# A change to a kernel

A Trainium2 kernel in raw Bass. Each change is traced through the code before it is run; then its result is given, and at the end why.

## The inputs

The reference program's inputs, by name, type and shape:

~~~text
L0_attn_x: float32 [4, 1024, 128]
L0_attn_norm_w: float32 [128]
L0_attn_norm_b: float32 [128]
L0_attn_W_in: float32 [256, 128]
L0_attn_b_in: float32 [256]
L0_attn_A: float32 [256, 16]
L0_attn_B_ssm: float32 [256, 16]
L0_attn_C_ssm: float32 [256, 16]
L0_attn_W_out: float32 [128, 256]
L0_attn_b_out: float32 [128]
L0_ffn_in_proj_w: float32 [384, 128]
L0_ffn_in_proj_b: float32 [384]
L0_ffn_out_proj_w: float32 [128, 128]
L0_ffn_out_proj_b: float32 [128]
L0_ffn_ln1_g: float32 [128]
L0_ffn_ln1_b: float32 [128]
L0_ffn_ln2_g: float32 [128]
L0_ffn_ln2_b: float32 [128]
L0_ffn_w_group: float32 [128, 4]
L0_ffn_b_group: float32 [4]
L0_ffn_w_expert: float32 [4, 128, 2]
L0_ffn_b_expert: float32 [4, 2]
L0_ffn_w1: float32 [8, 128, 256]
L0_ffn_b1: float32 [8, 256]
L0_ffn_w2: float32 [8, 256, 128]
L0_ffn_b2: float32 [8, 128]
L1_attn_W_kv_down: float32 [128, 128]
L1_attn_W_k_up: float32 [128, 128]
L1_attn_W_v_up: float32 [128, 128]
L1_attn_W_q: float32 [128, 128]
L1_attn_W_q_rope: float32 [128, 32]
L1_attn_W_k_rope: float32 [128, 32]
L1_attn_W_o: float32 [128, 128]
L1_ffn_ln1_w: float32 [128]
L1_ffn_ln1_b: float32 [128]
L1_ffn_w_qkv: float32 [128, 384]
L1_ffn_w_proj: float32 [128, 128]
L1_ffn_ln2_w: float32 [128]
L1_ffn_ln2_b: float32 [128]
L1_ffn_gate_w: float32 [128, 8]
L1_ffn_gate_b: float32 [8]
L1_ffn_w1: float32 [8, 128, 512]
L1_ffn_w2: float32 [8, 512, 128]
~~~

## The kernel

This version passes the check below. Parts that the changes do not touch are left out, as marked.

~~~python
from collections import namedtuple
from contextlib import ExitStack
import numpy as np
import concourse.bass as bass
from concourse import mybir
F32 = mybir.dt.float32
BF16 = mybir.dt.bfloat16
I32 = mybir.dt.int32
ACT = mybir.ActivationFunctionType
ALU = mybir.AluOpType
AX = mybir.AxisListType
B, S, D = 4, 1024, 128
NT = 32
H, HD = 16, 8
UNITS = B * H
PAIRS = UNITS // 2
NPB = 8
EPS = 1e-5
NEG = -1.0e30
AHEAD = 3
ETILES, GROUP = 15, 3
EGROUPS = ETILES // GROUP
SLOTS = 128 * ETILES
WXN, XS, HTN = 3, 3, 3
LEAD = 26
SIDE, PACE, AV_US = 2, 0.5, 1.0
Step = namedtuple("Step", "kind a banks n more")
class Gate:
    def __init__(self, e):
        self.e, self.met = e, {}
    def wait_ge(self, sem, n):
        if n > self.met.get(id(sem), 0):
            self.e.wait_ge(sem, n)
            self.met[id(sem)] = n
COST = {
    "ln_stats": (("DVE", 1.15),), "ln_rate": (("DVE", 1.25), ("POOL", 2.0)), "ln_out": (("POOL", 3.2),),
    "turned": (("PE", 1.1), ("ACT", 0.7)), "qk": (("PE", 0.95),), "qk_out": (("ACT", 1.35),),
    "qk_parts": (("POOL", 3.1), ("SP", 2.0), ("DMA", 2.3)), "rope": (("PE", 0.95),), "rope_mul": (("DVE", 0.7),),
    "rope_out": (("DVE", 0.7), ("ACT", 0.7)), "rope_parts": (("POOL", 3.1), ("SP", 3.8), ("DMA", 2.3)),
    "v": (("PE", 1.1),), "v_out": (("ACT", 1.2),), "max_cut": (("POOL", 1.0),),
    "send": (("PE", 0.25), ("ACT", 0.3), ("SP", 0.7), ("DMA", 2.2)), "os": (("ACT", 0.6),),
    "spread": (("SP", 3.2), ("DMA", 2.2)), "rate_in": (("SP", 0.7), ("DMA", 2.5)), "rate": (("DVE", 1.0),),
    "rate_out": (("SP", 0.7), ("DMA", 2.5)), "rate_back": (("SP", 0.7), ("DMA", 5.5)), "scale": (("POOL", 1.4),),
    "proj": (("PE", 1.1),), "proj_out": (("DVE", 1.2),), "affine": (("POOL", 4.8),), "after0": (("POOL", 7.1),),
    "residual": (("POOL", 2.4),), "logits": (("PE", 0.9), ("DVE", 0.3)), "first": (("DVE", 1.4),),
    "gate0": (("DVE", 1.6), ("ACT", 1.0)), "gate0_end": (("DVE", 1.7),), "gate1": (("DVE", 0.25),),
    "rank": (("PE", 0.9), ("DVE", 1.4)), "place": (("DVE", 1.1),), "whose": (("DVE", 1.1),),
    "scatter": (("POOL", 2.0), ("DMA", 3.5)), "wload": (("POOL", 1.0), ("DMA", 5.0)), "xload": (("SP", 0.7), ("DMA", 4.5)),
    "xturn": (("PE", 0.85), ("ACT", 0.7)), "up": (("PE", 1.1), ("ACT", 0.75)), "down": (("PE", 1.1), ("DVE", 0.3)),
    "ystore": (("SP", 0.7), ("DMA", 3.0)), "collect": (("POOL", 2.0), ("DMA", 4.0)), "add_moe": (("DVE", 2.6),),
    "store": (("DVE", 0.7), ("SP", 0.7)), "fetch": (("SP", 1.4), ("DMA", 3.0)),
}
LATER = 1.0e9
class Order:
    def __init__(self):
        self.steps, self.number, self.step_of = [], {}, {}
        self.uses, self.base = [0] * 8, 4
        self.total = {}
        self.at = {k: 0.0 for k in ("PE", "ACT", "DVE", "POOL", "SP")}
        self.free, self.end = [0.0] * 8, {}
    def do(self, kind, *a, banks=(), after=0.0, frees=True, **more):
        n = self.number.get(kind, 0) + 1
        self.number[kind] = n
        s = Step(kind, a, tuple(banks), n, more)
        self.steps.append(s)
        self.step_of[(kind,) + a] = s
        t = after
        for i, (engine, us) in enumerate(COST.get(kind, ())):
            t = max([t] + [self.free[k] for k, _ in banks if self.free[k] < LATER] if engine == "PE" else [t])
            t = self.spend(engine, t, us)
            if engine != "PE" and (i == 0 or COST[kind][i - 1][0] == "PE"):
                for k, _ in banks:
                    self.free[k] = t
        if not frees:
            for k, _ in banks:
                self.free[k] = LATER
        self.end[(kind,) + a] = t
        return t
    def spend(self, engine, t, us):
        if engine in self.at:
            t = self.at[engine] = max(self.at[engine], t + 0.1) + us
            return t
        return t + us
    def nth(self, kind, *a):
        return self.step_of[(kind,) + a].n
    def bank(self, k):
        self.uses[k] += 1
        return k, self.uses[k]
    def ring(self):
        return sorted(range(self.base, self.base + 3), key=lambda k: self.free[k])
    def misc(self, i=0):
        k = self.ring()[i]
        if self.free[k] >= LATER:
            raise RuntimeError("no bank")
        return self.bank(k)
    def holds(self):
        return any(self.free[k] >= LATER for k in range(self.base, self.base + 3))
    def count(self, name, by):
        self.total[name] = self.total.get(name, 0) + by
        return self.total[name]
class Layer:
    def __init__(self, number):
        self.number, self.causal = number, number == 1
        if self.causal:
            self.mains = [(kt, hh, qh, max(0, 128 * kt - 512 * qh)) for kt in range(8) for hh in range(2)
                          for qh in range(kt // 4, 2)]
            self.q_at, self.k_at = (slice(0, 3, 2), slice(1, 4, 2), slice(4, 5)), (slice(2, 4), slice(1, 5, 3), slice(0, 1))
            self.slots, self.scale = 6, 1.0 / float(np.sqrt(40.0))
        else:
            self.mains = [(kt, hh, qh, 0) for kt in range(8) for hh in (1, 0) for qh in range(2)]
            self.q_at, self.k_at = (slice(3, 6), slice(0, 2), slice(2, 3)), (slice(1, 4), slice(0, 5, 4), slice(5, 6))
            self.slots, self.scale = 16, 1.0 / float(np.sqrt(8.0))
        self.n2 = len(self.mains)
        self.tiles = self.n2 * PAIRS
    def slot(self, u):
        return u % 6 if self.causal else (u + 4 * self.number) % 16
LAYERS = [Layer(i) for i in range(3)]
def user_before(L, u):
    ly = LAYERS[L]
    if u >= ly.slots:
        return L, u - ly.slots
    s = ly.slot(u)
    if L == 0 or (L == 1 and s < 2):
        return None
    if L == 1:
        return 0, max(v for v in range(UNITS) if LAYERS[0].slot(v) // 4 + 2 == s)
    return 1, max(v for v in range(UNITS) if LAYERS[1].slot(v) == 2 + s // 4)
def order_of_work():
    P = Order()
# ... lines 130 to 132 left out
    def run(g):
        for _ in g:
            pass
    def chained(gens):
        gens, live = list(gens), []
        while gens or live:
            if gens:
                live.append(gens.pop(0))
            for _ in range(AHEAD):
                for g in list(live):
                    if next(g, live) is live:
                        live.remove(g)
                    yield 0.0
    def take(name):
        while name in locks:
            yield None
        locks.add(name)
    def ln(site, b, t=0.0):
        for half in range(2):
            t = P.do("ln_stats", site, b, half, after=t)
            yield t
        t = P.do("ln_rate", site, b, after=t)
        yield t
        for half in range(2):
            t = P.do("ln_out", site, b, half, after=t)
            yield t
    def turned(site, b, t=0.0):
        for i in range(2):
            t1 = P.do("turned", site, b, i, banks=(P.misc(),), after=t)
            yield t1 if i else t
    def ssm_in(b):
        yield from ln("s1", b)
        yield from ln("s2", b)
        yield 0.0
        yield from turned("s2", b)
    def next_scratch():
        mo["scratch"] = 1 - mo["scratch"]
        return mo["scratch"]
    def parts(kind, L, b, c, which, rows, copies, s, t):
        scratch_user[s] = ((b, s, P.count(("parts", b, s), 16 * copies)),)
        return P.do(kind + "_parts", L, b, c, which, slot=s, rows=rows, after=t)
    def qkv(L, b, t=0.0):
        ly = LAYERS[L]
# ... lines 176 to 205 left out
    def norm_qkv(L, b, t=0.0):
# ... lines 207 to 218 left out
    def project(site, b):
        L = int(site[1])
# ... lines 221 to 233 left out
    def dispatch(M, b, t):
        yield t
        k = P.misc()
        t = P.do("rank", M, b, banks=(k,), after=t, frees=False)
        yield t
        t = P.do("place", M, b, banks=(k,), after=t)
        yield t
        t = P.do("whose", M, b, after=t)
        for i in range(4):
            yield t - 0.5
            P.do("scatter", M, b, i, total=P.count(("scatter", b), 32), after=t)
    def experts(M, b):
        first = mo["tile"]
# ... lines 247 to 249 left out
        def xload(q, t=0.0):
            if q < EGROUPS:
                k = (first // GROUP + q) % XS
                here["x", q] = P.do("xload", M, b, q, slot=k, total=P.count(("xload", k), 16), after=t)
        def wload(j):
            if j < ETILES:
                k = j if last and j >= WXN else (first + j) % WXN
                t = here["down", j - WXN] if j >= WXN and not last else 0.0
                here["w", j] = P.do("wload", M, b, j, slot=k, total=P.count(("wload", k), 16), after=t)
        def up(j):
            here["up", j] = P.do("up", M, b, j, banks=(P.misc(),))
        def down(j):
            here["down", j] = P.do("down", M, b, j, banks=(P.misc(),))
            freed.append(j)
            if j % GROUP == GROUP - 1:
                k = P.step_of["xload", M, b, j // GROUP].more["slot"]
                t = P.do("ystore", M, b, j // GROUP, total=P.count(("ystore", k), 16), after=here["down", j])
                here["y", j // GROUP] = t
                xload(j // GROUP + 2, t)
        def xturn(q):
            if q < EGROUPS:
                here["turned", q] = P.do("xturn", M, b, q, banks=(P.misc(),), after=here["x", q])
# ... lines 272 to 313 left out
    def collect(M, b):
        t = max(P.end["ystore", M, b, q] for q in range(EGROUPS))
        for i in range(4):
            t1 = P.do("collect", M, b, i, total=P.count(("collect", b), 32), stored=[P.total["ystore", k] for k in range(XS)],
                      after=t)
            yield t1 - 4.0 if i < 3 else t1
# ... lines 320 to 342 left out
    def between(b):
        yield from take(b % 2)
        yield from project("p1", b)
        yield from norm_qkv(2, b, P.end["proj_out", "p1", b, 2 * b + 1])
# ... lines 347 to 366 left out
    def one_step(w):
        w[0] = next(w[2], LATER)
        holder[:] = [w] if P.holds() else []
        if w[0] == LATER:
            work.remove(w)
            ended.add(w[1])
    def beside(now):
        for w in holder or work[:SIDE]:
            if w[0] is None:
                one_step(w)
            if w in work and w[0] is not None and w[0] <= now:
                one_step(w)
                return True
        return False
    def finish(key):
        while key not in ended:
            beside(min(w[0] for w in holder or work[:SIDE] if w[0] is not None))
    main_bank, max_bank, tile_end, unit_end, sent, av_end = {}, {}, {}, {}, {}, {}
    units = [(ly.number, u + hh, qt) for ly in LAYERS for u in range(0, UNITS, 2) for qt in range(8) for hh in range(2)]
    halves = [(ly.number, t) for ly in LAYERS for t in range(0, ly.tiles, 2)]
    heads = [(ly.number, u) for ly in LAYERS for u in range(UNITS)]
    groups = [(ly.number, q) for ly in LAYERS for q in range(ly.tiles // 4)]
    thirds, take_units = 0, []
    for h in range(-LEAD, len(halves)):
        n = -(thirds // 3)
        thirds += 4 if h >= 0 and LAYERS[halves[h][0]].causal else 3
        n += thirds // 3
        take_units.append(units[thirds // 3 - n:thirds // 3])
    pair_end = {(L, t // LAYERS[L].n2): h for h, (L, t) in enumerate(halves)}
    to_fetch, to_cut, to_send, to_av, to_spread = list(heads), [], [], list(groups), []
    def fetch():
        L, u = to_fetch[0]
        ly = LAYERS[L]
        if u % H == 0:
            finish(("qkv", L, u // H))
        before = user_before(L, u)
        if before is not None:
            lb = LAYERS[before[0]]
            before = main_bank[before[0], lb.n2 * (before[1] // 2 + 1) - 1]
        n = 2 + 2 * (u < ly.slots) if not ly.causal else (8 if u % H < ly.slots else 4) + (u < ly.slots)
        P.do("fetch", L, u, before=before, total=P.count(("slot", ly.slot(u)), 16 * n),
             zero=P.count("zero", 1) if ly.causal and u >= ly.slots else 0)
        to_fetch.pop(0)
    def may_fetch(now):
        if not to_fetch:
            return False
        L, u = to_fetch[0]
        before = user_before(L, u)
        if u % H == 0 and ("qkv", L, u // H) not in ended:
            return False
        if before is not None:
            last = (before[0], LAYERS[before[0]].n2 * (before[1] // 2 + 1) - 1)
            if last not in tile_end or tile_end[last] > now:
                return False
        return True
    def cut():
        L, u = to_cut.pop(0)
        t = P.do("max_cut", L, u, bank=max_bank[L, u, 7], after=unit_end[L, u, 7])
        to_send.append((t, L, u))
    def send():
        t, L, u = to_send.pop(0)
        sent[L, u] = P.do("send", L, u, banks=(P.misc(),), total=P.count(("sent", u % 4), 16), after=t)
    def spread():
        t, L, pr = to_spread.pop(0)
        b = pr // 8
        if pr % 8 == 0 and (L, b) > (0, 1):
            finish(("W", L, b - 2) if b >= 2 else ("W", L - 1, b + 2))
        P.do("spread", L, pr, total=P.count(("spread", pr % 2), 80), after=t)
        if pr % 8 == 7:
            work.append([P.end["spread", L, pr], ("qkv", L + 1, b), (ffn0, between, ffn1)[L](b)])
    def av():
        L, gg = to_av.pop(0)
        per = LAYERS[L].n2 // 4
        t = max(tile_end[L, 4 * gg + i] for i in range(4))
        last = gg % per == per - 1
        bank = P.bank(3) if gg % per == 0 else P.step_of["av", L, gg - 1].banks[0]
        P.do("av", L, gg, banks=(bank,), done=0 if last else P.count("av", 1))
        if gg % per == 0:
            t = max(t, P.free[3])
        av_end[L, gg] = P.spend("PE", t, AV_US)
        if last:
            P.do("os", L, gg // per, banks=(bank,), after=av_end[L, gg])
            to_spread.append((P.end["os", L, gg // per], L, gg // per))
    def score(h):
        mains, us, L = (), [], None
        if 0 <= h < len(halves):
            L, t = halves[h]
            mains = [(t + i, P.bank(k)) for i, k in enumerate(P.ring()[0:2])]
            main_bank.update(((L, t), k) for t, k in mains)
        for a in take_units[h + LEAD]:
            k = 4 + 2 * (P.count("unit", 1) % 2)
            max_bank[a] = P.bank(k)
            us.append((a, max_bank[a]))
        P.do("score", h, L=L, mains=mains, units=us)
        pe = P.at["PE"]
        for i in range(2):
            for t, (k, _) in mains[i:i + 1]:
                ly = LAYERS[L]
                kt, hh, qh, c0 = ly.mains[t % ly.n2]
                if kt == 0:
                    pe = max(pe, sent[L, 2 * (t // ly.n2) + hh])
                pe = max(pe, P.free[k]) + (0.22 if not ly.causal else 0.3 + (512 - c0) / 2400)
                before = tile_group(L, t, NPB)
                ready = max(pe, av_end[before] if before is not None else 0.0)
                P.free[k] = tile_end[L, t] = P.spend("ACT", ready, 0.07 + (512 - c0) / 970)
            for (Lu, u, qt), (k, _) in us:
                n = 128 * (qt + 1) if LAYERS[Lu].causal else 1024
                pe = max(pe, P.free[k]) if i == 0 else pe
                pe += n / 4800 if LAYERS[Lu].causal else 0.02 if mains else 0.22
                if i == 1:
                    P.free[k] = unit_end[Lu, u, qt] = P.spend("DVE", pe, 0.15 + n / 950)
                    if qt == 7:
                        to_cut.append((Lu, u))
        P.at["PE"] = pe
    def tile_group(L, t, back):
        if t >= back:
            return L, (t - back) // 4
        return (L - 1, (LAYERS[L - 1].tiles + t - back) // 4) if L else None
    def can_score(h):
        t = [sorted(P.free[k] for k in range(3))[1]] if 0 <= h < len(halves) else [0.0]
        n = P.total.get("unit", 0)
        t += [P.free[4 + 2 * ((n + 1 + i) % 2)] for i, _ in enumerate(take_units[h + LEAD][:2])]
        return max(t)
    P.do("begin")
    run(chained(ssm_in(b) for b in range(B)))
# ... lines 492 to 499 left out
    P.base = 0
    P.free = [P.at["PE"]] * 8
# ... lines 502 to 539 left out
    P.main_bank = main_bank
    return P
M0, E0, M1 = 96, 104, 61
def build(nc, ins, out):
    P = order_of_work()
    steps, step_of = P.steps, P.step_of
    with ExitStack() as ctx:
        def sb(name, shape, dt=F32):
            return ctx.enter_context(nc.sbuf_tensor(name, shape, dt))
        def sem(name):
            return ctx.enter_context(nc.semaphore(name))
        X = sb("X", [128, NT, 128])
        Z = sb("Z", [128, NT, 128])
        W = sb("W", [128, 16, 128])
        ZT = sb("ZT", [128, 2048])
        VP = sb("VP", [128, NT, 168])
        PB = sb("PB", [128, NPB, 512])
        OS = sb("OS", [128, 2, 512])
        WT = sb("WT", [128, 2440])
        RK = sb("RK", [128, 12288])
        SC = sb("SC", [128, 2, 1280])
        YR = sb("YR", [64, 512])
        RP = sb("RP", [64, 2048])
        WX = sb("WX", [128, WXN, 1024])
        XSB = sb("XSB", [128, XS, 128 * GROUP])
        XT = sb("XT", [128, 2, 128 * GROUP])
        HT = sb("HT", [128, HTN, 512])
        identf = sb("identf", [128, 128])
        identb = sb("identb", [128, 128], BF16)
        maskb = sb("maskb", [128, 256], BF16)
# ... lines 570 to 576 left out
        halves = sb("halves", [128, 8])
# ... lines 578 to 582 left out
        OHB = sb("OHB", [128, 64], BF16)
        IX = sb("IX", [128, 8], I32)
        WI = sb("WI", [128, ETILES], I32)
        gb = sb("gb", [128, 20])
        DC = sb("DC", [128, 128])
        idx = sb("idx", [128, 8])
        rk = sb("rk", [128, 24])
        bank = [ctx.enter_context(nc.psum_tensor(f"bank{i}", [128, 512], F32))[:, :] for i in range(4)]
        unit = [ctx.enter_context(nc.psum_tensor(f"unit{i}", [128, 1024], F32)) for i in range(2)]
        bank += [unit[i // 2][:, 512 * (i % 2):512 * (i % 2) + 512] for i in range(4)]
        QD = nc.dram_tensor("q_parts", (B, 6, 128, 1024), BF16, kind="Internal").ap()
        KD = nc.dram_tensor("k_parts", (B, 6, 128, 1024), BF16, kind="Internal").ap()
        RQD = nc.dram_tensor("rq_parts", (B, 5, 32, 1024), BF16, kind="Internal").ap()
        XSD = [nc.dram_tensor("x_sorted%d" % b, (SLOTS, 128), F32, kind="Internal").ap() for b in range(B)]
        YSD = [nc.dram_tensor("y_sorted%d" % b, (SLOTS, 128), F32, kind="Internal").ap() for b in range(B)]
        DEN = nc.dram_tensor("sums", (B, 16, 1024), F32, kind="Internal").ap()
        REC = nc.dram_tensor("rates", (B, 16, 1024), F32, kind="Internal").ap()
        RKD = nc.dram_tensor("rk_parts", (B, 5, 32, 1024), BF16, kind="Internal").ap()
# ... lines 601 to 612 left out
        spread_sem = [sem("spread%d" % k) for k in range(2)]
# ... lines 614 to 624 left out
        VH = VP[:, :, 0:144].rearrange("p t (h c) -> p t h c", c=9)
        WL = WT[:, 576:1920]
        WF = WL[:, 896:1216]
        rp = (WL[:, 1216:1280], WL[:, 1280:1344])
        ZS, WS = RK[:, 0:4096], RK[:, 5632:9728].rearrange("p (t d) -> p t d", d=128)
# ... lines 630 to 641 left out
        LN_OF = {"s1": (X, Z), "s2": (Z, WS), "n0": (X, Z), "g0": (Z, Z), "a0": (Z, Z), "n1": (X, Z), "m2": (X, Z),
                 "n2": (Z, W), "g1": (Z, W)}
        TURN_OF = {"s2": (WS, 0), "n0": (Z, None), "g0": (Z, None), "n1": (Z, None),
                   "n2": (W, 24), "g1": (W, 26)}
        W2 = WT[:, 1920:2440]
        W_QKV = ((WT[:, 0:128], WT[:, 128:256], WT[:, 256:384]), (WL[:, 448:576], WF[:, 0:128], WF[:, 128:256]),
                 (W2[:, 0:128], W2[:, 128:256], W2[:, 256:384]))
        B_QK = ((cols[:, 4:5], cols[:, 5:6]), (cols[:, 6:7], cols[:, 6:7]), (cols[:, 6:7], cols[:, 6:7]))
        def slot(L, u, k, r0=0, r1=128):
            s, r = LAYERS[L].slot(u), 0
            o = 2048 * s + 512 * k
            if not LAYERS[L].causal:
                o, r = 4096 + 1024 * (s // 2) + 512 * k, 64 * (s % 2)
            return RK[r + r0:r + r1, o:o + 512].bitcast(BF16)
        def scratch(s, rows):
            return (SC[0:rows, s, 0:512], SC[0:rows, s, 512:1024].bitcast(BF16), SC[0:rows, s, 1024:1280].bitcast(BF16))
        def weights(k):
            return WX[:, k, :] if k < WXN else RK[:, 1024 * (k - WXN):1024 * (k - WXN) + 1024]
        def expert(s):
            nf, wx = (2, 4)[s.a[0]], weights(s.more["slot"])
            return (wx[:, 0:128 * nf], wx[:, 128 * nf:256 * nf], wx[:, 512:514], wx[:, 514:642])
        def toks(t, b):
            return t[:, 8 * (b % 2):8 * (b % 2) + 8, :] if t is W else t[:, 8 * b:8 * b + 8, :]
        def by_vector(site, b):
            return site in ("s1", "s2") or (site, b) in (("n0", 0), ("g1", B - 1))
        def heads_of(b):
            return toks(W, b).rearrange("p a b -> p (a b)")
        def rates_of(b):
            return ZT[:, 1024 * (b % 2):1024 * (b % 2) + 1024]
        def turned_cols(t, n=1):
            return ZT[:, 128 * (t % 16):128 * (t % 16) + 128 * n]
        def g3(i, k):
            return gs[:, i, 0:8 * k].rearrange("p (t k) -> p t k", k=k)
        def g1(i):
            return gs[:, i, 0:8]
        def wide(ap, k, n=8):
            return ap.unsqueeze(2).broadcast_to((128, n, k))
        def taken(g, uses):
            for k, n in uses:
                g.wait_ge(bank_free[k], n)
        def filled(g, uses):
            for k, n in uses:
                g.wait_ge(bank_full[k], n)
        def open_banks(g, uses):
            for k, n in uses:
                g.wait_ge(bank_free[k], n - 1)
        def av_ended(g, L, t):
            s = step_of["av", L, t // 4]
            if s.more["done"]:
                g.wait_ge(av_done, s.more["done"])
            else:
                filled(g, s.banks)
        def loaded(g, *names):
            for n in names:
                g.wait_ge(ld[n], 16)
        def after_w(g, L, b):
            if b >= 2 or L:
                site, v = L if b >= 2 else L - 1, b - 2 if b >= 2 else b + 2
                if site == 0:
                    g.wait_ge(moe_added, P.nth("add_moe", v))
                elif site == 1:
                    filled(g, step_of["turned", "n2", v, 1].banks)
                else:
                    g.wait_ge(stored, P.nth("store", v, 2 * v + 1))
        def sorted_t(M, b, j):
            x = step_of["xturn", M, b, j // GROUP]
            return XT[:, x.n % 2, 128 * (j % GROUP):128 * (j % GROUP) + 128]
        def prob(L, t):
            return PB[:, t % NPB, :]
        def tile_before(L, t, back):
            return (L, t - back) if t >= back else (L - 1, LAYERS[L - 1].tiles + t - back) if L else None
        def tensor(e):
            g = Gate(e)
            def main(L, t, use):
                ly, (k, n) = LAYERS[L], use
                kt, hh, qh, c0 = ly.mains[t % ly.n2]
                u = 2 * (t // ly.n2) + hh
                qs, ks = slice(512 * qh + c0, 512 * qh + 512), slice(128 * kt, 128 * kt + 128)
                diag = ly.causal and kt // 4 == qh
                if kt == 0:
                    g.wait_ge(sent_sem[u % 4], step_of["send", L, u].more["total"])
                g.wait_ge(bank_free[k], n - 1)
                if ly.causal:
                    e.matmul(bank[k][:, c0:512], slot(L, u, 1)[:, ks], slot(L, u, 0)[:, qs], start=True, stop=False)
                    p = e.matmul(bank[k][:, c0:512], slot(L, u, 3)[:, ks], slot(L, u, 2)[:, qs], start=False, stop=not diag)
                else:
                    p = e.matmul(bank[k][:, :], slot(L, u, 1, 0, 64)[:, ks], slot(L, u, 0, 0, 64)[:, qs], start=True, stop=True)
                if diag:
                    p = e.matmul(bank[k][:, c0:c0 + 128], identb[:, :], maskb[:, 128:256], start=False, stop=True)
                p.then_inc(bank_full[k], 1)
            def maximum(v, i, use):
                (L, u, qt), (k, n) = v, use
                ly, rows = LAYERS[L], 128 if LAYERS[L].causal else M1
                end = 128 * (qt + 1) if ly.causal else 1024
                c0, c1 = 512 * i, min(512 * i + 512, end)
                if c0 >= end:
                    return
                if qt == 0 and i == 0:
                    f = step_of["fetch", L, u].more
                    g.wait_ge(slot_sem[ly.slot(u)], f["total"])
                    g.wait_ge(zeroed, f["zero"])
                    loaded(g, "idb", "mask")
                if i == 0:
                    g.wait_ge(bank_free[k + 1], P.uses[k + 1])
                    g.wait_ge(bank_free[k], n - 1)
                diag = ly.causal and c1 == end
                p = e.matmul(unit[k // 2 - 2][:, c0:c1], slot(L, u, 0, 0, rows)[:, 128 * qt:128 * qt + 128],
                             slot(L, u, 1, 0, rows)[:, c0:c1], start=True, stop=not diag)
                if diag:
                    p = e.matmul(unit[k // 2 - 2][:, c1 - 128:c1], identb[:, :], maskb[:, 0:128], start=False, stop=True)
                if c1 == end:
                    p.then_inc(bank_full[k], 1)
            for s in steps:
# ... lines 755 to 768 left out
                elif kind == "ssm":
# ... lines 770 to 779 left out
                    p.then_inc(bank_full[k1], 1)
                    g.wait_ge(bank_free[k2], n2 - 1)
                    for i, rep in enumerate((a_rep, b_rep)):
                        for c in range(2):
# ... lines 784 to 806 left out
                elif kind == "fold":
                    (k, n), = s.banks
                    loaded(g, "w_l1")
                    g.wait_ge(bank_free[k], n - 1)
                    e.matmul(bank[k][:, 0:320], WL[:, 0:128], WL[:, 128:448], start=True, stop=True).then_inc(bank_full[k], 1)
                elif kind == "qk":
                    L, b, c, which = a
# ... lines 814 to 818 left out
                    g.wait_ge(bank_free[k], n - 1)
                    e.matmul(bank[k][:, :], W_QKV[L][which], turned_cols(4 * c, 4), start=True, stop=True).then_inc(bank_full[k], 1)
                elif kind == "rope":
                    L, b, c, i = a
                    (k, n), = s.banks
                    g.wait_ge(rope_w, 1)
                    g.wait_ge(bank_free[k], n - 1)
                    e.matmul(bank[k][0:64, :], rp[i], turned_cols(4 * c, 4), start=True, stop=True).then_inc(bank_full[k], 1)
                elif kind == "v":
                    L, b, c = a
# ... lines 829 to 834 left out
                elif kind == "score":
                    for i in range(2):
                        if s.a[0] % 2 == 0:
                            for t, use in s.more["mains"][i:i + 1]:
                                main(s.more["L"], t, use)
                            for v, use in s.more["units"]:
                                maximum(v, i, use)
                        else:
                            for v, use in s.more["units"]:
                                maximum(v, i, use)
                            for t, use in s.more["mains"][i:i + 1]:
                                main(s.more["L"], t, use)
                elif kind == "send":
# ... lines 848 to 851 left out
                    g.wait_ge(bank_free[k], n - 1)
                    e.transpose(bank[k][0:24, 0:64].bitcast(BF16), pts[:, 0:24], identb[:, :]).then_inc(bank_full[k], 1)
                elif kind == "av":
                    L, q = a
                    ly = LAYERS[L]
                    (k, n), = s.banks
                    g.wait_ge(pool_init, 1)
                    pr = 4 * q // ly.n2
                    taken(g, step_of["v_out", L, pr // 8, 2 * (pr // 8) + 1].banks)
                    taken(g, [P.main_bank[L, 4 * q + 3]])
                    g.wait_ge(bank_free[k], n - 1)
                    for t in range(4 * q, 4 * q + 4):
                        kt, hh, qh, c0 = ly.mains[t % ly.n2]
                        h, j = 2 * (pr % 8) + hh, 2 * hh + qh
                        p = e.matmul(bank[k][32 * j:32 * j + 32, c0:512], VP[:, 8 * (pr // 8) + kt, 9 * h:9 * h + 32],
                                     prob(L, t)[:, c0:512], start=(kt == 0), stop=(kt == (3 + 4 * qh if ly.causal else 7)))
                    p.then_inc(av_done if s.more["done"] else bank_full[k], 1)
                elif kind == "proj":
                    site, b, c = a
                    (k, n), = s.banks
                    wo = {"p0": WT[:, 384:512], "p1": WL[:, 640:768], "p2": W2[:, 384:512]}[site]
                    loaded(g, {"p0": "w_l0", "p1": "w_l1", "p2": "w_l2"}[site])
                    g.wait_ge(scaled, P.nth("scale", int(site[1]), b, c % 2))
                    g.wait_ge(bank_free[k], n - 1)
                    for j in range(4):
                        t = 4 * (c % 2) + j
                        p = e.matmul(bank[k][:, 128 * j:128 * j + 128], heads_of(b)[:, 128 * t:128 * t + 128], wo, start=True, stop=True)
                    p.then_inc(bank_full[k], 1)
                elif kind == "logits":
# ... lines 881 to 886 left out
                    for j in range(8):
                        p = e.matmul(bank[k][:, wd * j:wd * j + wd], turned_cols(8 * b + j), (WT, W2)[M][:, 512:512 + wd],
                                     start=True, stop=True)
                    p.then_inc(bank_full[k], 1)
                elif kind == "rank":
# ... lines 892 to 898 left out
                    for t in range(1, 8):
                        e.matmul(bank[k][:, 8 * t:64], ones, oh[:, 0:64 - 8 * t], start=False, stop=(t == 7))
                    e.matmul(bank[k][:, 64:128], ones, oh, start=True, stop=True).then_inc(bank_full[k], 1)
                elif kind == "xturn":
                    M, b, q = a
                    (k, n), = s.banks
                    x = step_of["xload", M, b, q].more
                    g.wait_ge(xloaded[x["slot"]], x["total"])
                    g.wait_ge(bank_free[k], n - 1)
                    for j in range(GROUP):
                        p = e.transpose(bank[k][:, 128 * j:128 * j + 128], XSB[:, x["slot"], 128 * j:128 * j + 128], identf[:, :])
                    p.then_inc(bank_full[k], 1)
                elif kind == "up":
                    M, b, j = a
                    (k, n), = s.banks
                    w = step_of["wload", M, b, j]
                    g.wait_ge(wloaded[w.more["slot"]], w.more["total"])
                    taken(g, step_of["xturn", M, b, j // GROUP].banks)
                    g.wait_ge(bank_free[k], n - 1)
# ... lines 918 to 931 left out
        def scalar(e):
            g = Gate(e)
            for s in steps:
# ... lines 935 to 996 left out
                elif kind == "send":
                    L, u = a
                    (k, n), = s.banks
                    g.wait_ge(sent_sem[u % 4], s.more["total"] - 16)
                    g.wait_ge(bank_full[k], n)
                    e.activation(nms[:, u % 4, :], bank[k][0:24, 0:64].bitcast(BF16), ACT.Copy).then_inc(bank_free[k], 1)
                elif kind == "score":
                    for t, (k, n) in s.more["mains"]:
                        L = s.more["L"]
# ... lines 1006 to 1009 left out
                        g.wait_ge(bank_full[k], n)
                        e.activation(prob(L, t)[:, c0:512], bank[k][:, c0:512], ACT.Exp, scale=LAYERS[L].scale).then_inc(bank_free[k], 1)
                elif kind == "os":
                    L, pr = a
                    (k, n), = s.banks
                    if pr >= 2 or L:
                        before = step_of["spread", L if pr >= 2 else L - 1, pr - 2 if pr >= 2 else PAIRS + pr - 2]
                        g.wait_ge(spread_sem[pr % 2], before.more["total"])
                    g.wait_ge(bank_full[k], n)
                    e.activation(OS[:, pr % 2, :], bank[k][:, :], ACT.Copy).then_inc(bank_free[k], 1)
                elif kind == "gate0":
                    b, = a
# ... lines 1022 to 1035 left out
                elif kind == "up":
# ... lines 1037 to 1043 left out
                    if M == 0:
                        g.wait_ge(wloaded[w.more["slot"]], w.more["total"])
                        e.activation(o[:, 0:128], bank[k][:, 0:128], ACT.Relu, bias=expert(w)[2][:, 0:1])
                        e.activation(o[:, 128:256], bank[k][:, 128:256], ACT.Relu, bias=expert(w)[2][:, 1:2]).then_inc(bank_free[k], 1)
                    else:
                        e.activation(o, bank[k][:, :], ACT.Gelu_apprx_tanh).then_inc(bank_free[k], 1)
        def vector(e):
            g = Gate(e)
            seq = [0]
            def tick(p):
                seq[0] += 1
                p.then_inc(v_seq, 1)
            def behind():
                g.wait_ge(v_seq, seq[0])
            for s in steps:
# ... lines 1059 to 1061 left out
                elif kind == "ln_stats":
# ... lines 1063 to 1077 left out
                    else:
                        g.wait_ge(ln_done, P.nth("ln_out", {"s2": "s1", "n2": "m2"}[site], b, 1))
                    for t in range(8 * b + 4 * half, 8 * b + 4 * half + 4):
                        p = e.bn_stats(st[:, t, :], src[:, t, :])
# ... lines 1082 to 1096 left out
                elif kind == "ssm":
                    (k2, n2), = s.banks[2:3]
                    g.wait_ge(bank_full[k2], n2)
                    e.tensor_scalar(bb[:, 0:1], bank[k2][:, 0:1], -1.0, None, ALU.mult).then_inc(ssm_bias, 1)
                    e.tensor_copy(bb[:, 1:2], bank[k2][:, 1:2]).then_inc(bank_free[k2], 1)
# ... lines 1102 to 1160 left out
                elif kind == "score":
                    for (L, u, qt), (k, n) in s.more["units"]:
# ... lines 1163 to 1165 left out
                        e.tensor_reduce(small[:, u % 4, qt:qt + 1], unit[k // 2 - 2][:, 0:128 * (qt + 1) if LAYERS[L].causal else 1024],
                                        AX.X, ALU.max, negate=True).then_inc(bank_free[k], 1)
                elif kind == "rate":
                    g.wait_ge(rate_in, 16 * s.n)
# ... lines 1170 to 1277 left out
                elif kind == "down":
# ... lines 1279 to 1283 left out
                    if M == 0:
                        g.wait_ge(wloaded[w.more["slot"]], w.more["total"])
                        e.tensor_tensor(o, bank[k][:, 0:128], expert(w)[3], ALU.add).then_inc(bank_free[k], 1)
                    else:
                        e.tensor_copy(o, bank[k][:, 0:128]).then_inc(bank_free[k], 1)
                elif kind == "add_moe":
                    b, = a
                    g.wait_ge(collected[b], step_of["collect", 0, b, 3].more["total"])
                    zs, ys = toks(Z, b), toks(W, b)
                    for t in range(8):
# ... lines 1294 to 1296 left out
                elif kind == "store":
                    b, c = a
                    xs = X[:, 4 * c:4 * c + 4, :]
                    g.wait_ge(residual, P.nth("residual", b))
                    g.wait_ge(collected[b], step_of["collect", 1, b, 3].more["total"])
                    e.tensor_tensor(xs, xs, toks(W, b)[:, 4 * (c % 2):4 * (c % 2) + 4, :], ALU.add).then_inc(stored, 1)
        def gpsimd(e):
            g = Gate(e)
            seq = [0]
            def tick(p):
                seq[0] += 1
                p.then_inc(g_seq, 1)
            def behind():
                g.wait_ge(g_seq, seq[0])
            tail = (pool_init, 1)
            for s in steps:
# ... lines 1313 to 1317 left out
                elif kind == "ln_rate":
# ... lines 1319 to 1323 left out
                    behind()
                    e.tensor_tensor(r, ve, halves[:, :], ALU.pow).then_inc(ln_rate, 1)
                    tail = (ln_rate, s.n)
                elif kind == "ssm":
# ... lines 1328 to 1450 left out
        def sync(e):
            g = Gate(e)
            n_out = 0
            for s in steps:
# ... lines 1455 to 1468 left out
                elif kind == "xload":
# ... lines 1470 to 1472 left out
                    if s.n > XS:
                        g.wait_ge(ystored[k], ystores[s.n - 1 - XS].more["total"])
                    e.dma_start(XSB[:, k, :].rearrange("p (j d) -> p j d", d=128),
                                XSD[b][r:r + 128 * GROUP, :].rearrange("(j p) d -> p j d", p=128)).then_inc(xloaded[k], 16)
# ... lines 1477 to 1483 left out
                elif kind == "fetch":
# ... lines 1485 to 1491 left out
                    if ly.causal:
# ... lines 1493 to 1496 left out
                        if h < ly.slots:
                            for k, src in enumerate((RQD[b, 0:3], RKD[b, 2:5], RQD[b, 2:5], RKD[b, 0:3])):
                                e.dma_start(slot(L, u, k, 0, 96), src).then_inc(slot_sem[t], 16)
                    else:
                        if u < ly.slots:
                            e.dma_start(slot(L, u, 0, 48, M1), ins["fill1"][0:M1 - 48, :]).then_inc(slot_sem[t], 16)
                            e.dma_start(slot(L, u, 1, 48, 64), ins["fill1"]).then_inc(slot_sem[t], 16)
                        e.dma_start(slot(L, u, 0, 0, 48), QD[b, :, rows, :]).then_inc(slot_sem[t], 16)
                        e.dma_start(slot(L, u, 1, 0, 48), KD[b, :, rows, :]).then_inc(slot_sem[t], 16)
                elif kind in ("qk_parts", "rope_parts"):
                    L, b, c, which = a
                    ly, t = LAYERS[L], s.more["slot"]
                    _, sp, low = scratch(t, s.more["rows"])
                    tc = slice(512 * (c % 2), 512 * (c % 2) + 512)
                    if kind == "qk_parts":
                        to = [((QD, KD)[which], 0, 128, (ly.q_at, ly.k_at)[which])]
                        g.wait_ge(qk_cut, s.n)
                    else:
                        to = [(RQD, 0, 32, ly.q_at), (RKD, 32, 32, ly.k_at)]
                        g.wait_ge(rope_cut, s.n)
                    for k, src in enumerate((sp[:, 0:512], sp[:, 512:1024], low)):
                        for dd, r0, nr, at in to:
                            o = dd[b, at[k], :, tc].rearrange("m p c -> p m c")
                            e.dma_start(o, src[r0:r0 + nr, :].unsqueeze(1).broadcast_to((nr, o.shape[1], 512))).then_inc(parts_sem[b][t], 16)
                elif kind == "spread":
                    L, pr = a
                    b, o = pr // 8, OS[:, pr % 2, :]
                    taken(g, step_of["os", L, pr].banks)
                    if pr % 8 == 0:
                        after_w(g, L, b)
                    for j in range(4):
                        h, qh = 2 * (pr % 8) + j // 2, j % 2
                        e.dma_start(heads_of(b)[8 * h:8 * h + 8, 512 * qh:512 * qh + 512], o[32 * j:32 * j + 8, :]).then_inc(spread_sem[pr % 2], 16)
                    e.dma_start(DEN[b, 2 * (pr % 8):2 * (pr % 8) + 2, :].rearrange("h (a q) -> (h a) q", a=2),
                                o[8:128:32, :]).then_inc(spread_sem[pr % 2], 16)
                elif kind == "rate_in":
                    L, b = a
                    for i in range(2):
                        g.wait_ge(spread_sem[i], step_of["spread", L, 8 * b + 6 + i].more["total"])
                    e.dma_start(DC[:, :], DEN[b].rearrange("h (a q) -> (h a) q", a=8)).then_inc(rate_in, 16)
                elif kind == "rate_out":
                    L, b = a
                    g.wait_ge(rate, s.n)
                    e.dma_start(REC[b].rearrange("h (a q) -> (h a) q", a=8), DC[:, :]).then_inc(rate_saved, 16)
                elif kind == "rate_back":
                    L, b = a
                    g.wait_ge(rate_saved, 16 * P.nth("rate_out", L, b))
                    e.dma_start(rates_of(b), REC[b].unsqueeze(1).broadcast_to((16, 8, 1024))).then_inc(rate_out, 16)
                elif kind == "send":
                    L, u = a
                    taken(g, s.banks)
                    r = M0 if LAYERS[L].causal else M1
                    e.dma_start(slot(L, u, 0, r, r + 3).rearrange("p (t c) -> p t c", t=8), nms[:, u % 4, :]).then_inc(sent_sem[u % 4], 16)
                elif kind == "store":
# ... lines 1551 to 1573 left out
def kernel(**I):
# ... lines 1575 to 1580 left out
    I = {k: _np.asarray(v) for k, v in I.items()}
    def chunks(a):
        n = a.shape[0] // 128
        return _np.concatenate([a[128 * c:128 * c + 128] for c in range(n)], axis=1)
    def rep4(a):
        z = _np.zeros((a.shape[0], 16), f32)
        return _np.concatenate([a, z] * 4, axis=1)
    def swap(a):
        return _np.concatenate([a[:, 16:32], a[:, 0:16]], axis=1)
# ... lines 1590 to 1598 left out
    rows = _np.stack([I["L0_attn_b_out"], I["L0_ffn_in_proj_b"][256:384], I["L0_ffn_out_proj_b"],
                      I["L0_ffn_ln1_g"], I["L0_ffn_ln1_b"], I["L0_ffn_ln2_g"], I["L0_ffn_ln2_b"]])
# ... lines 1601 to 1603 left out
    mask = _np.concatenate([m_max, m_main], axis=1).astype(ml_dtypes.bfloat16)
# ... lines 1605 to 1622 left out
    be = I["L0_ffn_b_expert"]
# ... lines 1624 to 1642 left out
    for name, a in arrays.items():
        a = _np.ascontiguousarray(a)
        feed[f"in_{name}"] = a
        aps[name] = nc.dram_tensor(f"in_{name}", a.shape, _mybir.dt.from_np(a.dtype), kind="ExternalInput").ap()
    out = nc.dram_tensor("out_0", (B * S, D), F32, kind="ExternalOutput").ap()
# ... lines 1648 to 1651 left out
~~~

## The check

Each version is built for the chip and then run in the instruction-level simulator with its race detector on. The run must end, and the outputs must be finite and agree with the reference within bounds. A version can fail by a data race, a semaphore race, a deadlock, NaN or inf, wrong values, a read of memory that it has not written, or a refusal by the build. The simulator fills memory that was never written with NaN and refuses most reads of bytes that still belong to an earlier tile.

## Change 1, to the kernel above

~~~diff
--- before.py
+++ after.py
@@ -23,7 +23,7 @@
 SLOTS = 128 * ETILES
 WXN, XS, HTN = 3, 3, 3
 LEAD = 26
-SIDE, PACE, AV_US = 2, 0.5, 1.0
+SIDE, PACE = 2, 0.5
 Step = namedtuple("Step", "kind a banks n more")
 class Gate:
     def __init__(self, e):
@@ -102,11 +102,13 @@
     def __init__(self, number):
         self.number, self.causal = number, number == 1
         if self.causal:
-            self.mains = [(kt, hh, qh, max(0, 128 * kt - 512 * qh)) for kt in range(8) for hh in range(2)
-                          for qh in range(kt // 4, 2)]
+            self.tiles_of = ((0, 1, 6, 7), (2, 3, 4, 5))
+            self.mains = [(kt, hh, qh, 128 * sum(q < kt for q in self.tiles_of[qh])) for kt in range(8) for hh in range(2)
+                          for qh in range(2) if kt <= self.tiles_of[qh][-1]]
             self.q_at, self.k_at = (slice(0, 3, 2), slice(1, 4, 2), slice(4, 5)), (slice(2, 4), slice(1, 5, 3), slice(0, 1))
             self.slots, self.scale = 6, 1.0 / float(np.sqrt(40.0))
         else:
+            self.tiles_of = ((0, 1, 2, 3), (4, 5, 6, 7))
             self.mains = [(kt, hh, qh, 0) for kt in range(8) for hh in (1, 0) for qh in range(2)]
             self.q_at, self.k_at = (slice(3, 6), slice(0, 2), slice(2, 3)), (slice(1, 4), slice(0, 5, 4), slice(5, 6))
             self.slots, self.scale = 16, 1.0 / float(np.sqrt(8.0))
@@ -386,12 +388,11 @@
     halves = [(ly.number, t) for ly in LAYERS for t in range(0, ly.tiles, 2)]
     heads = [(ly.number, u) for ly in LAYERS for u in range(UNITS)]
     groups = [(ly.number, q) for ly in LAYERS for q in range(ly.tiles // 4)]
-    thirds, take_units = 0, []
+    sevenths, take_units = 0, []
     for h in range(-LEAD, len(halves)):
-        n = -(thirds // 3)
-        thirds += 4 if h >= 0 and LAYERS[halves[h][0]].causal else 3
-        n += thirds // 3
-        take_units.append(units[thirds // 3 - n:thirds // 3])
+        n = sevenths // 7
+        sevenths += 8 if h >= 0 and LAYERS[halves[h][0]].causal else 7
+        take_units.append(units[n:sevenths // 7])
     pair_end = {(L, t // LAYERS[L].n2): h for h, (L, t) in enumerate(halves)}
     to_fetch, to_cut, to_send, to_av, to_spread = list(heads), [], [], list(groups), []
     def fetch():
@@ -431,7 +432,7 @@
         b = pr // 8
         if pr % 8 == 0 and (L, b) > (0, 1):
             finish(("W", L, b - 2) if b >= 2 else ("W", L - 1, b + 2))
-        P.do("spread", L, pr, total=P.count(("spread", pr % 2), 80), after=t)
+        P.do("spread", L, pr, total=P.count(("spread", pr % 2), 96 if L == 1 else 80), after=t)
         if pr % 8 == 7:
             work.append([P.end["spread", L, pr], ("qkv", L + 1, b), (ffn0, between, ffn1)[L](b)])
     def av():
@@ -443,7 +444,8 @@
         P.do("av", L, gg, banks=(bank,), done=0 if last else P.count("av", 1))
         if gg % per == 0:
             t = max(t, P.free[3])
-        av_end[L, gg] = P.spend("PE", t, AV_US)
+        widest = max(512 - LAYERS[L].mains[(4 * gg + i) % LAYERS[L].n2][3] for i in range(4))
+        av_end[L, gg] = P.spend("PE", t, 0.15 + widest / 600)
         if last:
             P.do("os", L, gg // per, banks=(bank,), after=av_end[L, gg])
             to_spread.append((P.end["os", L, gg // per], L, gg // per))
@@ -465,7 +467,7 @@
                 kt, hh, qh, c0 = ly.mains[t % ly.n2]
                 if kt == 0:
                     pe = max(pe, sent[L, 2 * (t // ly.n2) + hh])
-                pe = max(pe, P.free[k]) + (0.22 if not ly.causal else 0.3 + (512 - c0) / 2400)
+                pe = max(pe, P.free[k]) + (0.22 if not ly.causal else 0.12 + (512 - c0) / 1200)
                 before = tile_group(L, t, NPB)
                 ready = max(pe, av_end[before] if before is not None else 0.0)
                 P.free[k] = tile_end[L, t] = P.spend("ACT", ready, 0.07 + (512 - c0) / 970)
@@ -666,6 +668,12 @@
             return site in ("s1", "s2") or (site, b) in (("n0", 0), ("g1", B - 1))
         def heads_of(b):
             return toks(W, b).rearrange("p a b -> p (a b)")
+        def half_of(L, qh, rows):
+            if not LAYERS[L].causal:
+                return rows[:, 512 * qh:512 * qh + 512]
+            return rows[:, 256:768] if qh else rows.rearrange("p (a c) -> p a c", c=256)[:, 0:4:3, :]
+        def half_as(L, qh, rows):
+            return rows.rearrange("p (a c) -> p a c", c=256) if LAYERS[L].causal and not qh else rows
         def rates_of(b):
             return ZT[:, 1024 * (b % 2):1024 * (b % 2) + 1024]
         def turned_cols(t, n=1):
@@ -712,22 +720,34 @@
             return (L, t - back) if t >= back else (L - 1, LAYERS[L - 1].tiles + t - back) if L else None
         def tensor(e):
             g = Gate(e)
+            def pieces(qh, c0, *tensors):
+                def cut(t, o):
+                    if qh:
+                        return [t[:, c0:512] if o else t[:, 256 + c0:768]]
+                    if c0 >= 256:
+                        return [t[:, c0:512] if o else t[:, 512 + c0:1024]]
+                    if c0:
+                        return [t[:, c0:256], t[:, 256:512] if o else t[:, 768:1024]]
+                    return [t.rearrange("p (a c) -> p a c", c=256)[:, 0:2 if o else 4:1 if o else 3, :]]
+                return list(zip(*(cut(t, i == 0) for i, t in enumerate(tensors))))
             def main(L, t, use):
                 ly, (k, n) = LAYERS[L], use
                 kt, hh, qh, c0 = ly.mains[t % ly.n2]
                 u = 2 * (t // ly.n2) + hh
-                qs, ks = slice(512 * qh + c0, 512 * qh + 512), slice(128 * kt, 128 * kt + 128)
-                diag = ly.causal and kt // 4 == qh
+                ks, diag = slice(128 * kt, 128 * kt + 128), ly.causal and kt in ly.tiles_of[qh]
                 if kt == 0:
                     g.wait_ge(sent_sem[u % 4], step_of["send", L, u].more["total"])
                 g.wait_ge(bank_free[k], n - 1)
                 if ly.causal:
-                    e.matmul(bank[k][:, c0:512], slot(L, u, 1)[:, ks], slot(L, u, 0)[:, qs], start=True, stop=False)
-                    p = e.matmul(bank[k][:, c0:512], slot(L, u, 3)[:, ks], slot(L, u, 2)[:, qs], start=False, stop=not diag)
+                    for first, (o, q0, q2) in enumerate(pieces(qh, c0, bank[k], slot(L, u, 0), slot(L, u, 2))):
+                        mask = diag and not first
+                        e.matmul(o, slot(L, u, 1)[:, ks], q0, start=True, stop=False)
+                        p = e.matmul(o, slot(L, u, 3)[:, ks], q2, start=False, stop=not mask)
+                        if mask:
+                            p = e.matmul(bank[k][:, c0:c0 + 128], identb[:, :], maskb[:, 128:256], start=False, stop=True)
                 else:
-                    p = e.matmul(bank[k][:, :], slot(L, u, 1, 0, 64)[:, ks], slot(L, u, 0, 0, 64)[:, qs], start=True, stop=True)
-                if diag:
-                    p = e.matmul(bank[k][:, c0:c0 + 128], identb[:, :], maskb[:, 128:256], start=False, stop=True)
+                    p = e.matmul(bank[k][:, :], slot(L, u, 1, 0, 64)[:, ks], slot(L, u, 0, 0, 64)[:, 512 * qh:512 * qh + 512],
+                                 start=True, stop=True)
                 p.then_inc(bank_full[k], 1)
             def maximum(v, i, use):
                 (L, u, qt), (k, n) = v, use
@@ -864,7 +884,7 @@
                         kt, hh, qh, c0 = ly.mains[t % ly.n2]
                         h, j = 2 * (pr % 8) + hh, 2 * hh + qh
                         p = e.matmul(bank[k][32 * j:32 * j + 32, c0:512], VP[:, 8 * (pr // 8) + kt, 9 * h:9 * h + 32],
-                                     prob(L, t)[:, c0:512], start=(kt == 0), stop=(kt == (3 + 4 * qh if ly.causal else 7)))
+                                     prob(L, t)[:, c0:512], start=(kt == 0), stop=(kt == (ly.tiles_of[qh][-1] if ly.causal else 7)))
                     p.then_inc(av_done if s.more["done"] else bank_full[k], 1)
                 elif kind == "proj":
                     site, b, c = a
@@ -1524,11 +1544,16 @@
                     taken(g, step_of["os", L, pr].banks)
                     if pr % 8 == 0:
                         after_w(g, L, b)
+                    sums = DEN[b, 2 * (pr % 8):2 * (pr % 8) + 2, :]
                     for j in range(4):
                         h, qh = 2 * (pr % 8) + j // 2, j % 2
-                        e.dma_start(heads_of(b)[8 * h:8 * h + 8, 512 * qh:512 * qh + 512], o[32 * j:32 * j + 8, :]).then_inc(spread_sem[pr % 2], 16)
-                    e.dma_start(DEN[b, 2 * (pr % 8):2 * (pr % 8) + 2, :].rearrange("h (a q) -> (h a) q", a=2),
-                                o[8:128:32, :]).then_inc(spread_sem[pr % 2], 16)
+                        e.dma_start(half_of(L, qh, heads_of(b)[8 * h:8 * h + 8, :]),
+                                    half_as(L, qh, o[32 * j:32 * j + 8, :])).then_inc(spread_sem[pr % 2], 16)
+                    if LAYERS[L].causal:
+                        for qh in range(2):
+                            e.dma_start(half_of(L, qh, sums), half_as(L, qh, o[32 * qh + 8:128:64, :])).then_inc(spread_sem[pr % 2], 16)
+                    else:
+                        e.dma_start(sums.rearrange("h (a q) -> (h a) q", a=2), o[8:128:32, :]).then_inc(spread_sem[pr % 2], 16)
                 elif kind == "rate_in":
                     L, b = a
                     for i in range(2):
~~~

### Trace

1. The hunks in order.
 - `AV_US` goes away and leaves `SIDE, PACE`.
 - `Layer` gains `tiles_of`. The causal `mains` are rebuilt, so `n2`, `tiles` and some `c0` change.
 - `thirds` becomes `sevenths`, which affects the contents of `take_units`.
 - The `spread` total becomes 96 for L == 1.
 - The estimated cost of `av` and of a causal main changes, which affects modelled times only.
 - `half_of` and `half_as` are new views.
 - `pieces` and the new `main` touch matmuls from RK slots into score banks 0 to 2.
 - The `av` stop flag changes, on bank 3.
 - The `spread` DMAs change: OS to W and DEN, on `spread_sem`.

2. New causal list. For qh 0 the last tile is 7, so kt runs 0..7. For qh 1 the last is 5, so kt runs 0..5. That gives 14 per head, `n2` = 28 and `tiles` = 896.
 - c0 for qh 0, kt 0..7: 0, 128, 256, 256, 256, 256, 256, 384.
 - c0 for qh 1, kt 0..5: 0, 0, 0, 128, 256, 384.
 - Packed columns of qh 0 are query tiles 0, 1, 6, 7. Columns from c0 on are exactly the tiles not below kt.
 - At kt = 2..5, tiles 6 and 7 need no mask, and kt is not in `tiles_of[0]`.
 - At kt = 6, c0 = 256 is tile 6. At kt = 7, c0 = 384 is tile 7. At qh 1, kt = 0 and 1 there is no mask, and kt = 2 masks at 0.
 Causality and coverage are exact.

3. Do groups of four and rings still divide? 28 / 4 = 7, so `per` = 7. Group 0 holds kt 0 for both heads and halves. Group 5 holds kt 5. Group 6 holds kt 6 hh 0, kt 6 hh 1, kt 7 hh 0, kt 7 hh 1. No group crosses a pair. `prob` uses `t % 8`; 896 = 8·112, so layer 2's tile 0 follows layer 1's tile 895 (slot 7) with slot 0. Its earlier user is `tile_before` = tile 888, in av group 222, an existing key. A pair has 14 halves, so a pair ends on a step boundary.

4. Do the maxima still stay ahead of the mains? A causal pair has 16 units per 14 halves, and 8/7 per half gives 16. At h = -26 the slice is `units[0:1]`. On entering layer 1 (h = 512), 26 + 512 = 538 units are taken, against the 512 belonging to layer 0. A middle pair p of layer 1 starts with 538 + 16p taken, and its own units end at 512 + 16(p+1), so there are 10 in hand, as in the other layers. At the end, (182 + 3584·3)/7 = 1562 exceeds 1536, so every unit is taken, and later slices are empty. At most two units fall in a step, on banks 4 and 6. The floor on both ends leaves no gap or repeat.

5. Can a changed order bring a deadlock? All engines walk one `steps` list. The estimate looks up `sent`, `av_end` and `tile_end`, which exist only after their steps. The main scheduling lines (502 to 539) are left out. `n2` enters the printed uses symbolically (`fetch`, `may_fetch`, `av`, `pair_end`), so these follow the new length. Lower or higher estimated times alter the interleaving and not the semaphores' targets, which come from `count` and `bank`.

6. `pieces` by hand.
 - qh 1, c0 = 128: bank[128:512] with query[384:768], which is tiles 3, 4, 5. Correct.
 - qh 0, c0 = 256: bank[256:512] with query[768:1024].
 - qh 0, c0 = 384: bank[384:512] with query[896:1024].
 - qh 0, c0 = 128: two pieces, bank[128:256] with query[128:256], and bank[256:512] with query[768:1024].
 - qh 0, c0 = 0: the slice parses as `0:(2 or 4):(1 or 3)`. The output is [128, 2, 256] over 512 columns. The queries are blocks 0 and 3 of four, also [128, 2, 256].
 The widest output is 512 fp32, one bank. The Trainium skill's SBUF page gives operands element steps in later dims with the partition in dim 0, and both views keep that. The 3-D view is the form worth a little doubt at the builder, though nothing printed makes it illegal.

7. Does the second piece's `start=True` damage the first? At kt = 1, qh 0 the order is: start on 128:256, add, mask add with stop, then start on 256:512, add with stop. The skill's PSUM page says first_mm clears the written bits of the whole bank in the quadrants, and not the data. The first piece is already complete, mask included, because `mask = diag and not first` puts the mask inside the first trip. Nothing accumulates into 128:256 afterwards. For a single piece with a diagonal, stop falls on the mask. For one without, `stop=not mask` is True on the second matmul. Interleaving the pieces would have been a fault; they run in sequence.

8. Signalling. `p.then_inc(bank_full[k], 1)` sits once after the loop, on the last matmul. The skill's TensorE page has matmuls complete in program order, so both pieces have landed. Exp reads `[c0:512]`, all written: at c0 = 128 the pieces cover 128..511. The few scalar lines unpacking c0 are left out, and c0 has the same tuple position.

9. `av`. At kt = 0 both halves have c0 = 0, so `start` writes all 512 columns of each 32-row quadrant j. Later trips add into subsets. Stop is at kt 7 for qh 0 and kt 5 for qh 1, and no trip of that j comes after. The last group (kt 6 and 7) touches only j = 0 and 2, and its final matmul increments `bank_full[3]`. Rows of j = 1 and 3 finished earlier on the same in-order engine. `os` then reads complete rows.

10. Slot reuse. `fetch` waits on the main at `n2*(u//2+1)-1`, now offset 27 (kt 7, hh 1, qh 0), issued after every read of both heads' slots. That closes the overwrite question.

11. `spread` for layer 1. Destination for qh 0: (8, 1024) viewed (8, 4, 256), blocks 0 and 3, so columns 0:256 and 768:1024. The source is (8, 2, 256). For qh 1 the destination is 256:768, a plain (8, 512). Together they fill all 1024 columns, in natural order, as the projection expects. Sums: `o[8:128:64]` is rows 8 and 72, j = 0 and 2, heads hh 0 and 1 of half 0. `o[40:128:64]` is rows 40 and 104, j = 1 and 3. Destination (2, 2, 256) or (2, 512) matches. Only dim 0 steps partitions.

12. Counts: four plus two DMAs make 6·16 = 96, matching `96 if L == 1`. The others have five, 80. Each parity has 16 pairs a layer: 1280 + 1536 + 1280 = 4096 at the end. The Trainium skill does not state a ceiling that this would pass. `os` waits for the previous same-parity total before OS is rewritten, and only then can the next spread increment, so no wait sees mixed increments. `rate_in` waits both parities' totals before reading DEN, so all four sums DMAs of the last pairs are in.

13. Is the max correction aligned? `send` writes `nms` into rows r..r+2 in natural query order (t = 8). `pieces` picks the same columns of slot 0 as of slot 2, so each query keeps its own maximum.

14. Remaining names: `diag` and `ks` are defined before use, `qs` is no longer used, and `AV_US` and `thirds` have no printed reader. No memory is added.

15. Weighing: the riskiest new access is the split score tile at kt = 1, qh 0, closed by the first piece finishing, mask included, before the second start. Next is the strided spread, closed by the row and column lists and by 96. What remains open is the left-out scheduler loop and acceptance of the 3-D matmul operands. The forecast is a pass.

Verdict before the run: it passes the check (chance of passing: 86 in 100).

### Result

The version passed the check. It also gave the right result on a Trainium2 chip.

## Why change 1 passed

A near version failed with a semaphore race:

~~~text
SemaphoreRace: Activation (I-21796) waits for semaphore $191 spread0 >= 1392, which can be met by SP (I-36573) (incremented it to 1296), SP (I-36574) (incremented it to 1312), SP (I-36575) (incremented it to 1328), SP (I-36576) (incremented it to 1344), SP (I-36577) (incremented it to 1360), SP (I-36578) (incremented it to 1376), SP (I-36579) (incremented it to 1392) and also by SP (I-36574) (incremented it to 1312), SP (I-36575) (incremented it to 1328), SP (I-36576) (incremented it to 1344), SP (I-36577) (incremented it to 1360), SP (I-36578) (incremented it to 1376), SP (I-36579) (incremented it to 1392), SP (I-36580) (incremented it to 1408): on hardware the wait may pass after either.
~~~

From that version to this one:

~~~diff
--- before.py
+++ after.py
@@ -433,5 +433,5 @@
         if pr % 8 == 0 and (L, b) > (0, 1):
             finish(("W", L, b - 2) if b >= 2 else ("W", L - 1, b + 2))
-        P.do("spread", L, pr, total=P.count(("spread", pr % 2), 112 if L == 1 else 80), after=t)
+        P.do("spread", L, pr, total=P.count(("spread", pr % 2), 96 if L == 1 else 80), after=t)
         if pr % 8 == 7:
             work.append([P.end["spread", L, pr], ("qkv", L + 1, b), (ffn0, between, ffn1)[L](b)])
@@ -1551,8 +1551,6 @@
                                     half_as(L, qh, o[32 * j:32 * j + 8, :])).then_inc(spread_sem[pr % 2], 16)
                     if LAYERS[L].causal:
-                        for h in range(2):
-                            for qh in range(2):
-                                r = 64 * h + 32 * qh + 8
-                                e.dma_start(half_of(L, qh, sums[h:h + 1, :]), half_as(L, qh, o[r:r + 1, :])).then_inc(spread_sem[pr % 2], 16)
+                        for qh in range(2):
+                            e.dma_start(half_of(L, qh, sums), half_as(L, qh, o[32 * qh + 8:128:64, :])).then_inc(spread_sem[pr % 2], 16)
                     else:
                         e.dma_start(sums.rearrange("h (a q) -> (h a) q", a=2), o[8:128:32, :]).then_inc(spread_sem[pr % 2], 16)
~~~

The place that could most easily break is the count for the layer 1 `spread`. It issues four head DMAs and then, under `if LAYERS[L].causal:`, two sums DMAs, each ending in `.then_inc(spread_sem[pr % 2], 16)`. That is 6 · 16 = 96, and the planner says `96 if L == 1 else 80`. `os` and `rate_in` wait for exactly that total, so every DMA must have landed.

The near version sent the sums one row at a time, four DMAs, so eight in all gave 128, while the planner counted 112. Layer 0 leaves `spread0` at 16 · 80 = 1280, and 1280 + 112 = 1392, the value in the message. SP I-36573 to I-36580 are eight increments, 1296 to 1408. The wait of Activation I-21796, likely the `os` of pair 2 in layer 1, could pass with any one of the eight still in flight. The skill's DMA page says completion is not FIFO per issuing engine.

The rule, from the message and the code: the planned total must equal the increments issued, unless each increment left out is ordered after the wait or after the increments the wait counted; otherwise the wait can be met by different sets of them.

The split matmul holds too: each piece finishes, mask included, before the next `start=True` clears the bank's bits.

The trace in hindsight. The forecast was right. Step 12 decided it, with six DMAs against 96; steps 6, 7, 9 and 11 close the tile and output mapping.

Step 1 is false in "which affects modelled times only": the times feed `ring()`, which sorts on `self.free`, and `may_fetch` and `beside`, which compare them with `now`, so bank choice and step order change. Step 5 is false in "not the semaphores' targets": `ring()` picks k and `bank(k)` counts its uses, so `bank_free` and `bank_full` targets can move; they stay consistent because every engine reads the same step.

Steps 5 and 8 rested partly on left-out lines. The pass settles the scheduler doubt and the 3-D matmul operands of step 6, on the chip as well.

To carry over. When a change alters how many DMAs a step issues on a semaphore, count the `then_inc` calls per trip and compare their sum with the planned total, separately for each branch. A total one DMA short lets a wait pass while one transfer is still in flight.
